# Patch attention, two delta-rule layers and a block-quantized feed-forward over image tokens

A Trainium2 kernel in raw Bass, and a series of changes to it. Each change is traced through the code, then its result is given.

The kernel runs one instruction stream per engine, and named semaphores order the streams; `EACH` gives by how much a per-layer semaphore rises in one of the two layers. The tensor engine writes matmul results into the eight banks of `ps`, and the scalar and vector engines read them out into SBUF. Inside `layer`, masked products of keys and queries go through `ps` into `apm`, a five-level loop builds a triangular inverse in `ttc` through banks 0 to 3, and banks 4 to 7 then carry the solves and the output. `keep_clock(bank, n)` issues `n` matmuls of constants into columns 0 to 319 of a bank; they carry no increment and nobody wants their result. The vector engine also runs `quantize`, which rounds blocks of 16 values, scaled by their largest, to 0, 0.5, 1, 1.5, 2, 3, 4 or 6 with a sign.

## The inputs

The reference program's inputs, by name, type and shape:

~~~text
x: float32 [64, 3, 84, 84]
L0_tok_pixel_masks: float32 [4, 1, 168, 168]
L0_tok_conv_w: float32 [256, 3, 14, 14]
L0_tok_class_emb: float32 [256]
L0_tok_la_ln_q_g: float32 [256]
L0_tok_la_ln_q_b: float32 [256]
L0_tok_la_wq: float32 [256, 256]
L0_tok_la_ln_kv_g: float32 [256]
L0_tok_la_ln_kv_b: float32 [256]
L0_tok_la_wkv: float32 [256, 512]
L0_tok_la_proj_w: float32 [256, 256]
L0_tok_la_proj_b: float32 [256]
L0_tok_ga_ln_q_g: float32 [256]
L0_tok_ga_ln_q_b: float32 [256]
L0_tok_ga_wq: float32 [256, 256]
L0_tok_ga_ln_kv_g: float32 [256]
L0_tok_ga_ln_kv_b: float32 [256]
L0_tok_ga_wkv: float32 [256, 512]
L0_tok_ga_proj_w: float32 [256, 256]
L0_tok_ga_proj_b: float32 [256]
L0_tok_mod_w: float32 [256, 256]
L0_tok_mod_b: float32 [256]
L0_attn_Wq: float32 [2, 256, 256]
L0_attn_Wk: float32 [2, 256, 256]
L0_attn_Wv: float32 [2, 256, 256]
L0_attn_Wb: float32 [2, 256, 8]
L0_attn_Wo: float32 [2, 256, 256]
L0_attn_onorm_w: float32 [2, 32]
L0_attn_norm1_w: float32 [2, 256]
L0_attn_norm2_w: float32 [2, 256]
L0_attn_Wg: float32 [2, 256, 1408]
L0_attn_Wd: float32 [2, 704, 256]
L0_attn_final_norm_w: float32 [256]
L0_ffn_w_gate: float32 [704, 256]
L0_ffn_w_up: float32 [704, 256]
L0_ffn_w_down: float32 [256, 704]
~~~

## The kernel

This version passes the check below. Parts that the changes do not touch are left out, as marked.

~~~python
from contextlib import ExitStack
import concourse.bass as bass
from concourse import mybir
ALU = mybir.AluOpType
ACT = mybir.ActivationFunctionType
AX = mybir.AxisListType
F32 = mybir.dt.float32
I32 = mybir.dt.int32
P = 128
C = 256
CH = C // P
H = 8
DH = C // H
HP = P // DH
IMGS = 64
SLOTS = 5
NT = IMGS * SLOTS
NW = 4 * IMGS
NP_ = 9
KC, KP = 5, 118
GRP = 3 * P
LAYERS = 2
INTER = 704
FC = 6
HALVES = 2
NG = 20
PJ = 5
NB = NG // 2
EPS_LN, EPS_RMS = 1e-5, 1e-6
SCALE = C ** -0.5
(V_CLS, V_LQG, V_LQB, V_LKG, V_LKB, V_LPB, V_GQG, V_GQB, V_GKG, V_GKB, V_GPB, V_MB, V_N1, V_N2, V_FW,
 V_ON) = (0, 2, 4, 6, 8, 10, 12, 14, 16, 18, 20, 22, 24, 28, 32, 34)
NVEC = 36
T_KV, T_Q, T_PR, T_GQ, T_GKV, T_GP, T_MOD = 0, 1024, 1536, 2048, 2560, 3584, 4096
NTW = 4608
L_Q, L_K, L_VB, L_B, L_O, L_G, L_D = 0, 512, 1024, 1552, 1568, 2080, 4896
NLW = 6432
K_ID, K_BLK, K_AP, K_IC, K_LV = 0, 128, 256, 384, 416
NK = 576
LEVELS = 5
NBW = INTER // 16
ROUND_HALF, ROUND_ONE, ROUND_TWO = 1.5 * 2 ** 22, 1.5 * 2 ** 23, 1.5 * 2 ** 24
TIE_DOWN = 1.0 - 2.0 ** -22
def build(nc, xp, cw_d, vec_d, wt_d, wl_d, wf_d, cst_d, out):
    ctx = ExitStack()
    with ctx:
        def sb(name, shape, dt=F32):
            return ctx.enter_context(nc.sbuf_tensor(name, shape, dt))
        class Names:
            pass
        vec = sb("vec", [P, NVEC])
        cst = sb("cst", [P, NK])
        cwb = sb("cwb", [P, 2 * KC * C])
        cmean = sb("cmean", [KP, KC])
# ... lines 55 to 125 left out
        h1 = sb("h1", [P, 3, C])
        xn = pf[:, 0:3 * C].rearrange("p (t n) -> p t n", t=3)
        stt = sb("stt", [P, 3, 6])
        mv = sb("mv", [P, 3, 2])
        rs3 = sb("rs3", [P, 3])
        xqT = pf[:, 3 * C:3 * C + CH * NT].rearrange("p (c n) -> p c n", c=CH)
        hh = big[:, 0:3 * INTER].rearrange("p (t n) -> p t n", t=3)
        sgu = big[:, 3 * INTER:4 * INTER]
        hqT = big[:, 3072:3072 + FC * NT].rearrange("p (i n) -> p i n", i=FC)
        qa = sb("qa", [P, 3, 48 * 16])
        qs = sb("qs", [P, 4, 48])
        ps = ctx.enter_context(nc.psum_tensor("ps", [P, 8, 512], F32))
        def bank32(b, r):
            return ps[r, b, 0:NT].rearrange("p (g n) -> p g n", n=32)
        def both(x, q):
            return x[32 * q:32 * q + 32, :, :].rearrange("p (a g) n -> p a (g n)", a=2)
        ident = cst[:, K_ID:K_ID + P]
        blk = cst[:, K_BLK:K_BLK + P]
        map_ = cst[:, K_AP:K_AP + P]
        ic = cst[:, K_IC:K_IC + 32]
        wkv = wt[:, T_KV:T_KV + 1024].rearrange("p (c n) -> p c n", c=CH)
        gwkv = wt[:, T_GKV:T_GKV + 1024].rearrange("p (c n) -> p c n", c=CH)
        def tw(at):
            return wt[:, at:at + 512].rearrange("p (c n) -> p c n", c=CH)
        def lw(at, n=C, c=CH):
            return wl[:, at:at + c * n].rearrange("p (c n) -> p c n", c=c)
# ... lines 152 to 154 left out
        wd = lw(L_D, C, FC)
        once = """cw vecs consts tokw ffnw cwc wkvg ones conv copied squared xsum red_mm red mean_mm centered
            csq var_mm rstd lnq q_mm q kv_mm k_used v_kept stat_mm rk score softmax attn vprod agg aggr_t aggT
            proj_mm loc kvb_mm kvb cls_mm cls_c cls_v cls_n gq_mm u ga_mean ga_c ga_sq ga_var ga_rs ga_n ga_s ga_max
            ga_e ga_sum ga_gv ga_agg ga_proj h0 mod_mm x_mean x_c x_sq x_var x_rs wq wq_t wqT
            zeros fin_sq fin_ms fin_rs fin_y h1_t h1 stats rs3 xn xq xq_t xqT gu_mm gate hh hq hq_t hqT
            out_mm outs stored"""
        EACH = {
            "lwa": 16, "lwb": 16, "x": 4, "n_sq": 2, "n_ms": 2, "n_rs": 4, "h": 4, "k_mm": 1, "q2_mm": 1, "bt_mm": 1,
            "v_mm": 1, "silu": 10, "ss_mm": 2, "rkq": 4, "kq": 5, "wbx": 1, "ap_mm": 3, "ap": 3, "y_mm": 2 * LEVELS, "y": 2 * (LEVELS - 1),
            "z_mm": 2 * (LEVELS - 1), "t": 4 * LEVELS, "u1_mm": 2, "u1": 1, "u1_two": 1, "r_mm": 2, "b2": 2, "u2_mm": 2, "u2": 1, "u2_two": 1,
            "o_mm": 1, "osq": 1, "oss": 1, "ors": 2, "on": 1, "o_t": 1, "oT": 3, "wo_mm": 2, "up_mm": FC, "sg": FC,
            "act": FC, "dn_mm": 2,
        }
        S = {n: ctx.enter_context(nc.semaphore("s_" + n)) for n in (*once.split(), *EACH)}
        s_x = [ctx.enter_context(nc.semaphore(f"s_patches{g}")) for g in range(6)]
        s_dq = ctx.enter_context(nc.semaphore("s_quant_step"))
        blk_ = ctx.enter_context(nc.Block())
        def load_layer(sp, l, what):
            if what == 0:
                sp.dma_start(wl[:, 0:L_G], wl_d[l, :, 0:L_G]).then_inc(S["lwa"], 16)
            else:
                sp.dma_start(wl[:, L_G:NLW], wl_d[l, :, L_G:NLW]).then_inc(S["lwb"], 16)
        @blk_.sync
        def _(sp):
            sp.dma_start(cw[:, :, :], cw_d).then_inc(S["cw"], 16)
            sp.dma_start(xg[:, 0], xp[0]).then_inc(s_x[0], 16)
            sp.dma_start(vec[:, :], vec_d).then_inc(S["vecs"], 16)
            sp.dma_start(cst[:, :], cst_d).then_inc(S["consts"], 16)
            sp.dma_start(xg[:, 1], xp[1]).then_inc(s_x[1], 16)
            sp.dma_start(wt[:, :], wt_d).then_inc(S["tokw"], 16)
# ... lines 186 to 204 left out
        def _(pool):
            nc.gpsimd.memset(ones[:, :], 1.0 / C).then_inc(S["ones"], 1)
            nc.gpsimd.memset(h1[:, 2, :], 0.0).then_inc(S["zeros"], 1)
            n = 0
            for g in range(6):
                pool.wait_ge(s_x[g], 16)
                hf = g // 3
                for a in range(3):
# ... lines 213 to 216 left out
                    if n and not (g % 3 == 0 and a == 1):
                        pool.wait_ge(S["xsum"], n)
                    nc.gpsimd.tensor_tensor(xs[:, hf], old, new, ALU.add).then_inc(S["xsum"], 1)
                    n += 1
            pool.wait_ge(S["attn"], 1)
# ... lines 222 to 227 left out
            for l in range(LAYERS):
# ... lines 229 to 231 left out
                nc.gpsimd.tensor_copy(wbx[:, :, :, :].rearrange("p c h d -> p (c h) d"),
                                      wb.rearrange("p c h -> p (c h)").unsqueeze(2).broadcast_to([P, CH * H, DH])
                                      ).then_inc(S["wbx"], 1)
        def rsqrt(act_, out_, in_, sem, eps, scale=1.0, k=None, layer=None):
            nc.scalar.activation(out_, in_, ACT.Ln, bias=eps, scale=scale).then_inc(S[sem], 1)
            act_.wait_ge(S[sem], k if layer is None else EACH[sem] * layer + k)
            nc.scalar.activation(out_, out_, ACT.Exp, scale=-0.5).then_inc(S[sem], 1)
        @blk_.scalar
        def _(act_):
            nc.scalar.preload_act_table_set("natural_log_exp_and_others")
            def square_group(g):
                if g == 3:
                    act_.wait_ge(S["stat_mm"], 1)
                for c in range(CH):
                    act_.wait_ge(S["copied"], 2 * g + c + 1)
                    nc.scalar.activation(sq[:, c, g % 3 * GRP:(g % 3 + 1) * GRP], pecT[:, c, g * GRP:(g + 1) * GRP],
                                         ACT.Square).then_inc(S["squared"], 1)
# ... lines 249 to 258 left out
            def red_sq(hf):
                if hf:
                    act_.wait_ge(S["var_mm"], hf)
                act_.wait_ge(S["centered"], hf + 1)
                nc.scalar.activation(redq[:, :, :], redc[:, :, :], ACT.Square).then_inc(S["csq"], 1)
            def red_rs(hf):
                act_.wait_ge(S["var_mm"], hf + 1)
                if hf:
                    act_.wait_ge(S["lnq"], 4 * hf)
                rsqrt(act_, rsr[:, :], ps[:, 5, 128:256], "rstd", EPS_LN, k=2 * hf + 1)
            def q_copy(hf):
                act_.wait_ge(S["q_mm"], hf + 1)
                nc.scalar.copy(q_sb[:, hf, :], ps[:, 5, 256:512]).then_inc(S["q"], 1)
            def rk_half(hf):
                act_.wait_ge(S["stat_mm"], hf + 1)
                rsqrt(act_, rk[:, hf, :], ps[:, 7 - hf, 0:NP_], "rk", EPS_LN, k=2 * hf + 1)
            def keep_v(un):
                hf, uu = divmod(un, 5)
                n = min(2, NP_ - 2 * uu)
                act_.wait_ge(S["kv_mm"], un + 1)
                nc.scalar.copy(v_sb[:, hf, 2 * uu:2 * uu + n, :],
                               ps[:, 2 + un % 2, 0:n * C].rearrange("p (n c) -> p n c", n=n)
                               ).then_inc(S["v_kept"], 1)
# ... lines 282 to 326 left out
            def norm(l, half):
                act_.wait_ge(S["x"], EACH["x"] * l + 2 + 2 * half)
                nc.scalar.activation(sqx[:, :, :], xT[:, :, :], ACT.Square).then_inc(S["n_sq"], 1)
                act_.wait_ge(S["n_ms"], EACH["n_ms"] * l + half + 1)
                rsqrt(act_, rs[:, :], ps[:, 0, 0:NT], "n_rs", EPS_RMS, k=2 * half + 1, layer=l)
            def layer(l):
                norm(l, 0)
                nc.scalar.preload_act_table_set("silu_and_others")
                act_.wait_ge(S["k_mm"], EACH["k_mm"] * l + 1)
                nc.scalar.activation(skq[:, 0], ps[:, 1:3, 0:NT], ACT.Silu).then_inc(S["silu"], 1)
                act_.wait_ge(S["q2_mm"], EACH["q2_mm"] * l + 1)
                nc.scalar.activation(skq[:, 1], ps[:, 3:5, 0:NT], ACT.Silu).then_inc(S["silu"], 1)
                for a in range(2):
                    act_.wait_ge(S["silu"], EACH["silu"] * l + a + 1)
                    nc.scalar.activation(kqsq[:, a], skq[:, a], ACT.Square).then_inc(S["silu"], 1)
                act_.wait_ge(S["bt_mm"], EACH["bt_mm"] * l + 1)
                nc.scalar.activation(bt[:, :, :], ps[:, 5:7, 0:NT], ACT.Tanh, scale=0.5).then_inc(S["silu"], 1)
                act_.wait_ge(S["v_mm"], EACH["v_mm"] * l + 1)
                for pj0, n, src in ((0, 2, ps[:, 7, 0:264]), (2, 2, ps[:, 0, 0:264]), (4, 1, ps[:, 7, 264:396])):
                    s = src.rearrange("p (j n) -> p j n", j=n)
                    dst = vs[:, 4 * pj0:4 * pj0 + 4 * n, :].rearrange("p (j h) d -> p j (h d)", j=n)
                    last = nc.scalar.activation(dst, s[:, :, 0:P], ACT.Silu)
                    if pj0 < 4:
                        last.then_inc(S["silu"], 1)
                    last = nc.scalar.activation(tb[:, 4 * pj0:4 * pj0 + 4 * n].rearrange("p (j h) -> p j h", j=n),
                                                s[:, :, P:P + 4], ACT.Tanh, scale=0.5)
                    last.then_inc(S["silu"], 1)
                nc.scalar.preload_act_table_set("natural_log_exp_and_others")
                for a in range(2):
                    act_.wait_ge(S["ss_mm"], EACH["ss_mm"] * l + a + 1)
                    rsqrt(act_, rkq[:, a], ps[:, 1 + 2 * a:3 + 2 * a, 0:NT], "rkq", EPS_RMS, k=2 * a + 1, layer=l)
                for lev in range(1, LEVELS):
                    for b in range(2):
                        act_.wait_ge(S["y_mm"], EACH["y_mm"] * l + 2 * lev + b + 1)
                        if lev > 1:
                            act_.wait_ge(S["z_mm"], EACH["z_mm"] * l + 2 * (lev - 2) + b + 1)
                        nc.scalar.copy(yc[:, NB * b:NB * (b + 1), :], bank32(b, slice(0, P))).then_inc(S["y"], 1)
                act_.wait_ge(S["u1_mm"], EACH["u1_mm"] * l + 1)
                nc.scalar.copy(both(uc, 0), ps[0:32, 4:6, 0:NT]).then_inc(S["u1"], 1)
                act_.wait_ge(S["u2_mm"], EACH["u2_mm"] * l + 1)
                nc.scalar.copy(both(uc, 1), ps[32:64, 4:6, 0:NT]).then_inc(S["u2"], 1)
                act_.wait_ge(S["o_mm"], EACH["o_mm"] * l + 1)
                nc.scalar.activation(osq[:, :, :].rearrange("p (a g) n -> p a (g n)", a=2), ps[:, 6:8, 0:NT],
                                     ACT.Square).then_inc(S["osq"], 1)
                act_.wait_ge(S["oss"], EACH["oss"] * l + 1)
                rsqrt(act_, oss[:, :], oss[:, :], "ors", EPS_RMS, scale=1.0 / DH, k=1, layer=l)
                norm(l, 1)
                nc.scalar.preload_act_table_set("silu_and_others")
                for i in range(FC):
                    act_.wait_ge(S["up_mm"], EACH["up_mm"] * l + i + 1)
                    if i >= 2:
                        act_.wait_ge(S["act"], EACH["act"] * l + i - 1)
                    if i < FC - 1:
                        nc.scalar.activation(sg[:, i % 2, :], ps[:, i % 3, 0:NT], ACT.Silu).then_inc(S["sg"], 1)
                    else:
                        nc.scalar.activation(sg[64:P, i % 2, :], ps[0:64, i % 3, 0:NT], ACT.Silu).then_inc(S["sg"], 1)
# ... lines 383 to 416 left out
        def _(dve):
            v = nc.vector
            steps = [0]
            def step(ins):
                steps[0] += 1
                ins.then_inc(s_dq, 1)
                dve.wait_ge(s_dq, steps[0])
            def quantize(src, nb, done):
                p = src.shape[0]
                s3 = src.rearrange("p (b n) -> p b n", n=16)
                am, scl, ri = (qs[0:p, k, 0:nb] for k in range(3))
                a, r1, r2 = (qa[0:p, k, 0:16 * nb] for k in range(3))
                def each(x):
                    return x.unsqueeze(2).broadcast_to([p, nb, 16])
                step(v.tensor_reduce(am, s3, AX.X, ALU.max, apply_absolute_value=True))
                step(v.tensor_scalar(scl, am, 1.0 / 6.0, 1e-12, ALU.mult, ALU.max))
                step(v.reciprocal(ri, scl))
                step(v.tensor_scalar(ri, ri, TIE_DOWN, None, ALU.mult))
                step(v.tensor_tensor(r1.rearrange("p (b n) -> p b n", n=16), s3, each(ri), ALU.mult))
                step(v.tensor_scalar(a.bitcast(I32), r1.bitcast(I32), 0x7FFFFFFF, None, ALU.bitwise_and))
                step(v.tensor_scalar(r2, a, 2.0, 4.0, ALU.max, ALU.min))
                v.tensor_scalar(r1, a, 2.0, ROUND_HALF, ALU.min, ALU.add)
                step(v.tensor_scalar(r2, r2, ROUND_ONE, ROUND_ONE, ALU.add, ALU.subtract))
                step(v.tensor_scalar(a, a, 4.0, ROUND_TWO, ALU.max, ALU.add))
                step(v.scalar_tensor_tensor(r2, r1, ROUND_HALF, r2, ALU.subtract, ALU.add))
                step(v.scalar_tensor_tensor(r2, a, ROUND_TWO + 6.0, r2, ALU.subtract, ALU.add))
                step(v.scalar_tensor_tensor(a.bitcast(I32), src.bitcast(I32), -0x80000000, r2.bitcast(I32),
                                            ALU.bitwise_and, ALU.bitwise_or))
                v.tensor_tensor(s3, a.rearrange("p (b n) -> p b n", n=16), each(scl), ALU.mult).then_inc(S[done], 1)
                dve.wait_ge(S[done], quantized.setdefault(done, 0) + 1)
                quantized[done] += 1
            quantized = {}
            dve.wait_ge(S["cw"], 16)
            v.tensor_reduce(cmean[:, :], cw[:, :, :], AX.X, ALU.add).then_inc(S["cwc"], 1)
            dve.wait_ge(S["cwc"], 1)
            v.tensor_scalar(cmean[:, :], cmean[:, :], 1.0 / C, None, ALU.mult).then_inc(S["cwc"], 1)
            dve.wait_ge(S["cwc"], 2)
            v.tensor_tensor(cwc[:, :, :], cw[:, :, :], cmean[:, :].unsqueeze(2).broadcast_to([KP, KC, C]),
                            ALU.subtract).then_inc(S["cwc"], 1)
            def copy_group(g):
                for c in range(CH):
                    i = 2 * g + c
                    dve.wait_ge(S["conv"], i + 1)
                    v.tensor_copy(pecT[:, c, g * GRP:(g + 1) * GRP], ps[:, i % 4, 0:GRP]).then_inc(S["copied"], 1)
# ... lines 461 to 467 left out
            v.tensor_scalar(clsv[:, 0:2], vec[:, V_CLS:V_CLS + 2], ps[:, 7, 0:1], None,
                            ALU.subtract).then_inc(S["cls_c"], 1)
            copy_group(1)
            dve.wait_ge(S["ffnw"], 16)
# ... lines 472 to 478 left out
            dve.wait_ge(S["cls_n"], 2)
            v.tensor_tensor(clsv[:, 6:8], clsv[:, 6:8], vec[:, V_GQB:V_GQB + 2], ALU.add).then_inc(S["cls_n"], 1)
            quantize(wf[:, INTER:2 * INTER], NBW, "wq")
            dve.wait_ge(S["gq_mm"], 1)
# ... lines 483 to 485 left out
            v.tensor_reduce(u[:, :, :].rearrange("p c h -> p (c h)"),
                            prod[:, :, :].rearrange("p c (h d) -> p (c h) d", h=H), AX.X, ALU.add).then_inc(S["u"], 1)
            copy_group(3)
            def red_a(hf):
                cols = slice(hf * P, (hf + 1) * P)
                dve.wait_ge(S["red_mm"], hf + 1)
                v.tensor_scalar(redT[:, :, cols], ps[:, 4, 0:C].rearrange("p (c n) -> p c n", c=2), 1.0 / NP_, None,
                                ALU.mult).then_inc(S["red"], 1)
            def red_b(hf):
                cols = slice(hf * P, (hf + 1) * P)
                dve.wait_ge(S["mean_mm"], hf + 1)
                dve.wait_ge(S["red"], hf + 1)
                v.tensor_tensor(redc[:, :, :], redT[:, :, cols],
                                ps[:, 5, 0:P].unsqueeze(1).broadcast_to([P, CH, P]), ALU.subtract
                                ).then_inc(S["centered"], 1)
            def red_c(hf):
# ... lines 502 to 509 left out
                for c in range(CH):
                    v.tensor_scalar(lnq[:, c, :], lnq[:, c, :], vec[:, V_LQB + c:V_LQB + c + 1], None,
                                    ALU.add).then_inc(S["lnq"], 1)
            ku = [0]
            def k_signal(ins):
                ku[0] += 1
                ins.then_inc(S["k_used"], 1)
            def scores_bias(hf):
                dve.wait_ge(S["q"], hf + 1)
                dve.wait_ge(S["kvb"], 1)
                if ku[0]:
                    dve.wait_ge(S["k_used"], ku[0])
                else:
                    dve.wait_ge(S["u"], 3)
                k_signal(v.tensor_tensor(prod[:, 0, :], q_sb[:, hf, :], kvb[:, 0:C], ALU.mult))
                dve.wait_ge(S["k_used"], ku[0])
                k_signal(v.tensor_reduce(qkb[:, hf, :], prod[:, 0, :].rearrange("p (h d) -> p h d", h=H), AX.X,
                                         ALU.add))
# ... lines 528 to 539 left out
            def softmax_a(hf):
                def nh(x):
                    return x.unsqueeze(1).broadcast_to([P, NP_, H])
# ... lines 543 to 547 left out
                dve.wait_ge(S["softmax"], 5 * hf + 1)
                v.tensor_tensor(s, s, nh(qkb[:, hf, :]), ALU.add).then_inc(S["k_used"], 1)
                ku[0] += 1
                dve.wait_ge(S["k_used"], ku[0])
                v.tensor_reduce(mx[:, :], s.rearrange("p n h -> p h n"), AX.X, ALU.max).then_inc(S["softmax"], 1)
                dve.wait_ge(S["softmax"], 5 * hf + 2)
                v.tensor_tensor(s, s, nh(mx[:, :]), ALU.subtract).then_inc(S["softmax"], 1)
            def softmax_b(hf):
                def nh(x):
                    return x.unsqueeze(1).broadcast_to([P, NP_, H])
                s = sc[:, hf]
                dve.wait_ge(S["score"], hf + 1)
                v.tensor_reduce(sm[:, :], s.rearrange("p n h -> p h n"), AX.X, ALU.add).then_inc(S["softmax"], 1)
                dve.wait_ge(S["softmax"], 5 * hf + 4)
                v.reciprocal(sm[:, :], sm[:, :]).then_inc(S["softmax"], 1)
# ... lines 563 to 567 left out
            def gather(hf):
# ... lines 569 to 576 left out
                if hf:
                    dve.wait_ge(S["aggr_t"], 1)
                v.tensor_reduce(agg[:, :], vv.rearrange("p n c -> p c n"), AX.X, ALU.add).then_inc(S["agg"], 1)
                dve.wait_ge(S["agg"], 2 * hf + 1)
                v.tensor_tensor(agg[:, :], agg[:, :], kvb[:, C:2 * C], ALU.add).then_inc(S["agg"], 1)
            def local(hf):
                dve.wait_ge(S["aggr_t"], hf + 1)
                if hf:
                    dve.wait_ge(S["proj_mm"], hf)
                v.tensor_copy(aggT[:, :, :], ps[:, 4, 0:C].rearrange("p (c n) -> p c n", c=2)).then_inc(S["aggT"], 1)
                dve.wait_ge(S["proj_mm"], hf + 1)
                cols = slice(hf * P, (hf + 1) * P)
                for c in range(CH):
                    v.scalar_tensor_tensor(locT[:, c, cols], ps[:, 5, c * P:(c + 1) * P],
                                           vec[:, V_LPB + c:V_LPB + c + 1], redT[:, c, cols], ALU.add, ALU.add
                                           ).then_inc(S["loc"], 1)
# ... lines 593 to 630 left out
            v.tensor_tensor(lga[:, :, :], locT[:, :, :], ps[:, 0, 0:NW].unsqueeze(1).broadcast_to([P, CH, NW]),
                            ALU.subtract).then_inc(S["ga_c"], 1)
            quantize(wf[:, 5 * INTER:6 * INTER], NBW, "wq")
            dve.wait_ge(S["ga_rs"], 2)
# ... lines 635 to 639 left out
            for c in range(CH):
                v.tensor_scalar(lga[:, c, :], lga[:, c, :], vec[:, V_GKB + c:V_GKB + c + 1], None,
                                ALU.add).then_inc(S["ga_n"], 1)
            gs = ps[:, 2, :].rearrange("p (j w t) -> p j w t", j=CH, w=4)
            gvp = ps[:, 3, :].rearrange("p (j w t) -> p j w t", j=CH, w=4)
            dve.wait_ge(S["ga_s"], 1)
            v.tensor_reduce(gmx[:, :, :], gs.rearrange("p j w t -> p j t w"), AX.X, ALU.max).then_inc(S["ga_max"], 1)
            dve.wait_ge(S["ga_max"], 1)
            v.tensor_tensor(ge[:, :, :, :], gs, gmx[:, :, :].unsqueeze(2).broadcast_to([P, CH, 4, IMGS]),
                            ALU.subtract).then_inc(S["ga_max"], 1)
            dve.wait_ge(S["mod_mm"], 1)
            for j in range(CH):
                v.tensor_scalar(hT0[:, j, 0:NW], ps[:, 6, j * NW:(j + 1) * NW], vec[:, V_MB + j:V_MB + j + 1], None,
                                ALU.add).then_inc(S["h0"], 1)
            dve.wait_ge(S["ga_e"], 1)
            v.tensor_reduce(gsum[:, :, :], ge[:, :, :, :].rearrange("p j w t -> p j t w"), AX.X, ALU.add
# ... lines 656 to 668 left out
            for j in range(CH):
                v.tensor_scalar(hT0[:, j, NW:NT], ps[:, 7, j * IMGS:(j + 1) * IMGS], vec[:, V_CLS + j:V_CLS + j + 1],
                                vec[:, V_GPB + j:V_GPB + j + 1], ALU.add, ALU.add).then_inc(S["h0"], 1)
            dve.wait_ge(S["x_mean"], 1)
            dve.wait_ge(S["h0"], 4)
            v.tensor_tensor(xT[:, :, :], hT0[:, :, :], ps[:, 0, 0:NT].unsqueeze(1).broadcast_to([P, CH, NT]),
                            ALU.subtract).then_inc(S["x_c"], 1)
            dve.wait_ge(S["x_rs"], 2)
            dve.wait_ge(S["x_c"], 1)
            for c in range(CH):
                v.tensor_tensor(xT[:, c, :], xT[:, c, :], rs[:, :], ALU.mult).then_inc(S["x"], 1)
            def normed(l, half, at):
                dve.wait_ge(S["n_rs"], EACH["n_rs"] * l + 2 * half + 2)
                dve.wait_ge(S["x"], EACH["x"] * l + 2 + 2 * half)
                for c in range(CH):
                    w = vec[:, at + 2 * l + c:at + 2 * l + c + 1]
                    v.scalar_tensor_tensor(hT[:, c, :], xT[:, c, :], w, rs[:, :], ALU.mult, ALU.mult
                                           ).then_inc(S["h"], 1)
            def layer(l):
                normed(l, 0, V_N1)
                dve.wait_ge(S["silu"], EACH["silu"] * l + 10)
                v.scalar_tensor_tensor(bv[:, :, :], tb.unsqueeze(2).broadcast_to([P, NG, DH]), 1.0, vs[:, :, :],
                                       ALU.add, ALU.mult).then_inc(S["kq"], 1)
                dve.wait_ge(S["rkq"], EACH["rkq"] * l + 2)
                v.tensor_tensor(kh[:, :, :], skq[:, 0], rkq[:, 0], ALU.mult).then_inc(S["kq"], 1)
# ... lines 694 to 699 left out
                for i, (pj, n) in enumerate(((0, 2), (2, 2), (4, 1))):
                    b = 4 * (i % 2)
                    dve.wait_ge(S["ap_mm"], EACH["ap_mm"] * l + i + 1)
                    v.tensor_tensor(apm[:, 4 * pj:4 * (pj + n), :].rearrange("p (j h) n -> p h j n", h=HP),
                                    ps[:, b:b + 4, 0:n * P].rearrange("p h (j n) -> p h j n", j=n),
                                    map_.unsqueeze(1).unsqueeze(1).broadcast_to([P, HP, n, P]), ALU.mult
                                    ).then_inc(S["ap"], 1)
                dve.wait_ge(S["kq"], EACH["kq"] * l + 5)
                for lev in range(LEVELS):
                    m = cst[:, K_LV + 32 * lev:K_LV + 32 * lev + 32].bitcast(I32)
                    for b in range(2):
# ... lines 711 to 714 left out
                        else:
                            dve.wait_ge(S["z_mm"], EACH["z_mm"] * l + 2 * (lev - 1) + b + 1)
                            dve.wait_ge(S["t"], EACH["t"] * l + i - 2)
                        v.copy_predicated(tc_[:, g, :], m.unsqueeze(1).broadcast_to([P, NB, 32]),
                                          bank32(b if lev == 0 else 2 + b, slice(0, P))).then_inc(S["t"], 1)
                        dve.wait_ge(S["t"], EACH["t"] * l + i + 1)
                        v.transpose(ttc[:, g, :].rearrange("p g n -> p (g n)"),
                                    tc_[:, g, :].rearrange("p g n -> p (g n)")).then_inc(S["t"], 1)
                dve.wait_ge(S["u1_mm"], EACH["u1_mm"] * l + 2)
                v.tensor_copy(both(uc, 2), ps[64:96, 4:6, 0:NT]).then_inc(S["u1_two"], 1)
                for a in range(2):
                    dve.wait_ge(S["r_mm"], EACH["r_mm"] * l + a + 1)
                    q = 2 * a + 1
                    v.tensor_tensor(both(bv, q), both(bv, q), ps[32 * q:32 * q + 32, 6:8, 0:NT], ALU.add
                                    ).then_inc(S["b2"], 1)
                dve.wait_ge(S["u2_mm"], EACH["u2_mm"] * l + 2)
                v.tensor_copy(both(uc, 3), ps[96:128, 4:6, 0:NT]).then_inc(S["u2_two"], 1)
                dve.wait_ge(S["osq"], EACH["osq"] * l + 1)
                v.tensor_reduce(oss[:, :], osq[:, :, :], AX.X, ALU.add).then_inc(S["oss"], 1)
                dve.wait_ge(S["ors"], EACH["ors"] * l + 2)
                v.tensor_tensor(osb[:, :, :].rearrange("p (a g) n -> p a g n", a=2),
                                ps[:, 6:8, 0:NT].rearrange("p a (g n) -> p a g n", n=32),
                                oss[:, :].rearrange("p (a g) -> p a g", a=2).unsqueeze(3).broadcast_to([P, 2, NB, DH]),
                                ALU.mult).then_inc(S["on"], 1)
                dve.wait_ge(S["o_t"], EACH["o_t"] * l + 1)
                onw = vec[:, V_ON + l:V_ON + l + 1]
# ... lines 741 to 745 left out
                for j in range(CH):
                    dve.wait_ge(S["wo_mm"], EACH["wo_mm"] * l + j + 1)
                    v.tensor_tensor(xT[:, j, :], xT[:, j, :], ps[:, 3 + j, 0:NT], ALU.add).then_inc(S["x"], 1)
                normed(l, 1, V_N2)
                for i in range(FC):
# ... lines 751 to 754 left out
                for j in range(CH):
                    dve.wait_ge(S["dn_mm"], EACH["dn_mm"] * l + j + 1)
                    v.tensor_tensor(xT[:, j, :], xT[:, j, :], ps[:, 6 + j, 0:NT], ALU.add).then_inc(S["x"], 1)
            for l in range(LAYERS):
                layer(l)
# ... lines 760 to 764 left out
            dve.wait_ge(S["fin_y"], 2)
            v.tensor_tensor(hT0[:, :, :], hT0[:, :, :], xT[:, :, :], ALU.add).then_inc(S["fin_y"], 1)
            dve.wait_ge(S["h1"], 2)
            for p in range(3):
# ... lines 769 to 794 left out
        def _(pe):
            mm = nc.tensor.matmul
            def norm_sum(out_, src, weights):
                for c in range(CH):
                    last = mm(out_, weights, src[:, c], start=(c == 0), stop=(c == CH - 1))
                return last
            def conv(g):
                pe.wait_ge(s_x[g], 16)
                for c in range(CH):
                    i = 2 * g + c
                    if i >= 4:
                        pe.wait_ge(S["copied"], i - 3)
                    for k in range(KC):
                        last = mm(ps[:, i % 4, 0:GRP], cwc[:, k, c * P:(c + 1) * P], xg[:, g, k, :],
                                  start=(k == 0), stop=(k == KC - 1))
                    last.then_inc(S["conv"], 1)
            def red(hf):
                pe.wait_ge(S["xsum"], 8 * hf + 8)
                if hf:
                    pe.wait_ge(S["red"], hf)
                for c in range(CH):
                    for k in range(KC):
                        last = mm(ps[:, 4, c * P:(c + 1) * P], cw[:, k, c * P:(c + 1) * P], xs[:, hf, k, :],
                                  start=(k == 0), stop=(k == KC - 1))
                last.then_inc(S["red_mm"], 1)
            def red_mean(hf):
                pe.wait_ge(S["red"], hf + 1)
                if hf:
                    pe.wait_ge(S["q"], hf)
                norm_sum(ps[:, 5, 0:P], redT[:, :, hf * P:(hf + 1) * P], ones[:, :]).then_inc(S["mean_mm"], 1)
            def red_var(hf):
                pe.wait_ge(S["csq"], hf + 1)
                norm_sum(ps[:, 5, P:2 * P], redq[:, :, :], ones[:, :]).then_inc(S["var_mm"], 1)
            def query(hf):
                pe.wait_ge(S["lnq"], 4 * hf + 4)
                for c in range(CH):
                    last = mm(ps[:, 5, C:2 * C], lnq[:, c, :], tw(T_Q)[:, c, :], start=(c == 0), stop=(c == CH - 1))
                last.then_inc(S["q_mm"], 1)
            def stat(hf):
                pe.wait_ge(S["squared"], 6 * hf + 6)
                for t in range(NP_):
                    for c in range(CH):
                        last = mm(ps[:, 7 - hf, t:t + 1], sq[:, c, t * P:(t + 1) * P], ones[:, 0:1],
                                  start=(c == 0), stop=(c == CH - 1))
                last.then_inc(S["stat_mm"], 1)
# ... lines 840 to 852 left out
            K_AT = [2 + 2 * (un + 1) + (4 if un >= 5 else 0) for un in range(10)]
            pe.wait_ge(S["cwc"], 3)
            conv(0)
            pe.wait_ge(S["ones"], 1)
            pe.wait_ge(S["vecs"], 16)
            norm_sum(ps[:, 7, 0:1], vec[:, V_CLS:V_CLS + 2].unsqueeze(2), ones[:, :]).then_inc(S["cls_mm"], 1)
            conv(1)
            pe.wait_ge(S["cls_v"], 1)
            norm_sum(ps[:, 7, 8:9], clsv[:, 2:4].unsqueeze(2), ones[:, :]).then_inc(S["cls_mm"], 1)
            pe.wait_ge(S["tokw"], 16)
            for c in range(CH):
# ... lines 864 to 896 left out
            def to_channels(hf):
                pe.wait_ge(S["agg"], 2 * hf + 2)
                if hf:
                    pe.wait_ge(S["aggT"], hf)
                else:
                    pe.wait_ge(S["red"], 2)
                for c in range(CH):
                    last = nc.tensor.transpose(ps[:, 4, c * P:(c + 1) * P], agg[:, c * P:(c + 1) * P], ident)
                last.then_inc(S["aggr_t"], 1)
# ... lines 906 to 923 left out
            pe.wait_ge(S["k_used"], K_AT[8])
            norm_sum(ps[:, 0, 0:NW], locT[:, :, :], ones[:, :]).then_inc(S["ga_mean"], 1)
            pe.wait_ge(S["k_used"], K_AT[9])
            pe.wait_ge(S["v_kept"], 10)
            pe.wait_ge(S["ga_sq"], 1)
            norm_sum(ps[:, 1, 0:NW], lga2[:, :, :], ones[:, :]).then_inc(S["ga_var"], 1)
            pe.wait_ge(S["rk"], 4)
            for j in range(CH):
# ... lines 932 to 973 left out
            pe.wait_ge(S["h0"], 4)
            norm_sum(ps[:, 0, 0:NT], hT0[:, :, :], ones[:, :]).then_inc(S["x_mean"], 1)
            pe.wait_ge(S["x_sq"], 1)
            norm_sum(ps[:, 1, 0:NT], sqx[:, :, :], ones[:, :]).then_inc(S["x_var"], 1)
            pe.wait_ge(S["wqT"], 10)
            pe.wait_ge(S["x_rs"], 1)
            def norm(l, half):
                pe.wait_ge(S["n_sq"], EACH["n_sq"] * l + half + 1)
                norm_sum(ps[:, 0, 0:NT], sqx[:, :, :], ones[:, :]).then_inc(S["n_ms"], 1)
            def keep_clock(bank, n):
                for _ in range(n):
                    mm(ps[:, bank, 0:NT], ones[:, :], cst[:, 0:NT], start=True, stop=True)
            def project_to(bank, w, j):
                for c in range(CH):
                    last = mm(ps[:, bank, 0:NT], w(c, j), hT[:, c, :], start=(c == 0), stop=(c == CH - 1))
                return last
            def layer(l):
                pe.wait_ge(S["lwa"], 16 * l + 16)
                pe.wait_ge(S["consts"], 16)
                if l:
                    pe.wait_ge(S["x"], EACH["x"] * l + 2)
                norm(l, 0)
                pe.wait_ge(S["x"], EACH["x"] * l + 2)
                keep_clock(7, 4)
                pe.wait_ge(S["h"], EACH["h"] * l + 2)
                for at, b, name in ((L_K, 1, "k_mm"), (L_Q, 3, "q2_mm")):
                    for j in range(CH):
                        last = project_to(b + j, lambda c, j: lw(at)[:, c, j * P:(j + 1) * P], j)
                    last.then_inc(S[name], 1)
                pe.wait_ge(S["wbx"], EACH["wbx"] * l + 1)
                for j in range(CH):
                    last = project_to(5 + j, lambda c, j: wbx[:, c, HP * j:HP * (j + 1), :].rearrange(
                        "p h d -> p (h d)"), j)
# ... lines 1007 to 1012 left out
                for a in range(2):
                    for c in range(CH):
                        last = mm(ps[64 * a:64 * a + 64, 7, 264:396], hT[:, c, NW:NT], wvb[:, c, a, :],
                                  start=(c == 0), stop=(c == CH - 1))
                last.then_inc(S["v_mm"], 1)
                for a in range(2):
                    pe.wait_ge(S["silu"], EACH["silu"] * l + a + 3)
                    for j in range(CH):
                        last = mm(ps[:, 1 + 2 * a + j, 0:NT], blk, kqsq[:, a, j, :], start=True, stop=True)
                    last.then_inc(S["ss_mm"], 1)
                pe.wait_ge(S["silu"], EACH["silu"] * l + 5)
                keep_clock(5, 8)
                pe.wait_ge(S["kq"], EACH["kq"] * l + 4)
                pe.wait_ge(S["silu"], EACH["silu"] * l + 10)
                for pj in range(PJ):
                    if pj == 4:
                        pe.wait_ge(S["ap"], EACH["ap"] * l + 1)
                    for a in range(2):
                        sq_, j = (2 * (pj // 2) + a, pj % 2) if pj < 4 else (4, a)
                        for h in range(HP):
                            r = slice(DH * h, DH * h + DH)
                            at = slice(IMGS * sq_, IMGS * sq_ + IMGS)
                            last = mm(ps[64 * a:64 * a + 64, 4 * (pj // 2 % 2) + h, P * (pj % 2):P * (pj % 2) + P],
                                      kh[r, j, at], kbq[r, :, j, at], start=True, stop=True)
                    if pj != 0 and pj != 2:
                        last.then_inc(S["ap_mm"], 1)
                pe.wait_ge(S["ap"], EACH["ap"] * l + 3)
                pe.wait_ge(S["kq"], EACH["kq"] * l + 5)
                for lev in range(LEVELS):
                    for b in range(2):
                        if lev:
                            pe.wait_ge(S["t"], EACH["t"] * l + 2 * (2 * (lev - 1) + b + 1))
                        for k in range(NB):
                            for q in range(4):
                                r = slice(32 * q, 32 * q + 32)
                                own = slice(32 * (q % 2), 32 * (q % 2) + 32)
                                last = mm(ps[r, b, 32 * k:32 * k + 32], apm[r, NB * b + k, own],
                                          tc_[r, NB * b + k, :] if lev else ic[r, :], start=True, stop=True)
                        last.then_inc(S["y_mm"], 1)
                    for b in range(2):
                        if lev:
                            pe.wait_ge(S["y"], EACH["y"] * l + 2 * (lev - 1) + b + 1)
                            for k in range(NB):
                                for q in range(4):
                                    r = slice(32 * q, 32 * q + 32)
                                    last = mm(ps[r, 2 + b, 32 * k:32 * k + 32], ttc[r, NB * b + k, :],
                                              yc[r, NB * b + k, :], start=True, stop=True)
                            last.then_inc(S["z_mm"], 1)
                def solve(q, rhs):
                    r = slice(32 * q, 32 * q + 32)
                    for g in range(NG):
                        last = mm(ps[r, 4 + g // NB, 32 * (g % NB):32 * (g % NB) + 32], ttc[r, g, :], rhs[r, g, :],
                                  start=True, stop=True)
                    return last
                pe.wait_ge(S["t"], EACH["t"] * l + 4 * LEVELS)
                for a in range(2):
                    solve(2 * a, bv).then_inc(S["u1_mm"], 1)
                for a in range(2):
                    pe.wait_ge(S["u1_two" if a else "u1"], l + 1)
                    for g in range(NG):
                        last = mm(ps[64 * a + 32:64 * a + 64, 6 + g // NB, 32 * (g % NB):32 * (g % NB) + 32],
                                  apm[64 * a:64 * a + 32, g, 32:64], uc[64 * a:64 * a + 32, g, :],
                                  start=True, stop=True)
                    last.then_inc(S["r_mm"], 1)
                for a in range(2):
                    pe.wait_ge(S["b2"], EACH["b2"] * l + a + 1)
                    solve(2 * a + 1, bv).then_inc(S["u2_mm"], 1)
                pe.wait_ge(S["b2"], EACH["b2"] * l + 2)
                for a in range(2):
                    pe.wait_ge(S["u2_two" if a else "u2"], l + 1)
                    r = slice(64 * a, 64 * a + 64)
                    for g in range(NG):
                        last = mm(ps[r, 6 + g // NB, 32 * (g % NB):32 * (g % NB) + 32], apm[r, g, 64:P], uc[r, g, :],
                                  start=True, stop=True)
                last.then_inc(S["o_mm"], 1)
                pe.wait_ge(S["on"], EACH["on"] * l + 1)
                for pj in range(PJ):
                    o_ = ps[:, 1, P * pj:P * pj + P] if pj < 4 else ps[:, 2, 0:P]
                    last = nc.tensor.transpose(o_, osb[:, 4 * pj:4 * pj + 4, :].rearrange("p g n -> p (g n)"), ident)
# ... lines 1092 to 1122 left out
            pe.wait_ge(S["fin_sq"], 1)
            norm_sum(ps[:, 0, 0:NT], sqx[:, :, :], ones[:, :]).then_inc(S["fin_ms"], 1)
            pe.wait_ge(S["fin_y"], 3)
            for p in range(3):
# ... lines 1127 to 1183 left out
def kernel(**inputs):
# ... lines 1185 to 1187 left out
    def a(name):
        return np.asarray(inputs[name])
    def rows(w, chunks):
        return w.reshape(chunks, P, -1).transpose(1, 0, 2).reshape(P, -1)
# ... lines 1192 to 1198 left out
    def vector(w):
        return w.reshape(CH, P).T
# ... lines 1201 to 1206 left out
    cols += [np.tile(a("L0_attn_onorm_w")[l], HP)[:, None] for l in range(LAYERS)]
# ... lines 1208 to 1224 left out
    for name, arr in arrays.items():
        arrays[name] = np.ascontiguousarray(arr)
        args.append(nc.dram_tensor(name, arr.shape, F32, kind="ExternalInput").ap())
    out = nc.dram_tensor("out", (IMGS, SLOTS, C), F32, kind="ExternalOutput").ap()
# ... lines 1229 to 1232 left out
~~~

## The check

Each version is built for the chip and then run in the instruction-level simulator with its race detector on. The run must end, and the outputs must be finite and agree with the reference within bounds. A version can fail by a data race (a PSUM bank conflict among them), a semaphore race, a deadlock, NaN or inf, wrong values, a read of memory that it has not written, or a refusal by the build. The simulator fills memory that was never written with NaN and refuses most reads of bytes that still belong to an earlier tile.

## Change 1, to the kernel above

~~~diff
--- before.py
+++ after.py
@@ -990,11 +990,7 @@
             def layer(l):
                 pe.wait_ge(S["lwa"], 16 * l + 16)
                 pe.wait_ge(S["consts"], 16)
-                if l:
-                    pe.wait_ge(S["x"], EACH["x"] * l + 2)
                 norm(l, 0)
-                pe.wait_ge(S["x"], EACH["x"] * l + 2)
-                keep_clock(7, 4)
                 pe.wait_ge(S["h"], EACH["h"] * l + 2)
                 for at, b, name in ((L_K, 1, "k_mm"), (L_Q, 3, "q2_mm")):
                     for j in range(CH):
@@ -1020,8 +1016,6 @@
                     for j in range(CH):
                         last = mm(ps[:, 1 + 2 * a + j, 0:NT], blk, kqsq[:, a, j, :], start=True, stop=True)
                     last.then_inc(S["ss_mm"], 1)
-                pe.wait_ge(S["silu"], EACH["silu"] * l + 5)
-                keep_clock(5, 8)
                 pe.wait_ge(S["kq"], EACH["kq"] * l + 4)
                 pe.wait_ge(S["silu"], EACH["silu"] * l + 10)
                 for pj in range(PJ):
~~~

The change removes both `keep_clock` calls from the tensor engine's `layer`, along with the waits on `x` and on `silu` at 5 that stood beside them. Two things are to be checked: whether the `n_sq` wait inside `norm` orders its write of bank 0 after every earlier access to that bank, and whether the `kq` and `silu` waits before the `pj` loop cover all earlier reads of banks 4 to 7.

`norm(l, 0)` still waits for `n_sq` at 2l + 1. That increment sits on a scalar-engine `Square` issued only once `x` reaches 4l + 2, the same count as in the deleted waits. Layer 0 needs 2, and both multiplications by `rs` that raise `x` follow `dve.wait_ge(S["x_c"], 1)`, so the `x_c` read of bank 0 is over. Layer 1 needs 6: two initial, two after `wo_mm`, two after `dn_mm`. Printed vector reads of bank 0 precede those last adds, and the `Silu` reads precede the `Square`, each on a strict FIFO queue. Bank 0 is free.

Before the `pj` loop the deleted wait asked `silu` for 10l + 5, while 10l + 10 remains. Ten counts cover the reads of bank 4 (second), banks 5 and 6 (fifth) and bank 7 (the last `Tanh`, behind the uncounted `Silu`). The `Ln` over banks 3 and 4 comes after all ten on the scalar queue, so the deleted wait never covered it, and the `kq` wait is untouched. The deleted matmuls carried no increment, so no other count moves.

Verdict: it passes the check.

Result: the version passed the check.

## Change 2, to the kernel above

~~~diff
--- before.py
+++ after.py
@@ -39,7 +39,7 @@
 NK = 576
 LEVELS = 5
 NBW = INTER // 16
-ROUND_HALF, ROUND_ONE, ROUND_TWO = 1.5 * 2 ** 22, 1.5 * 2 ** 23, 1.5 * 2 ** 24
+ROUND_HALF = 1.5 * 2 ** 22
 TIE_DOWN = 1.0 - 2.0 ** -22
 def build(nc, xp, cw_d, vec_d, wt_d, wl_d, wf_d, cst_d, out):
     ctx = ExitStack()
@@ -132,7 +132,7 @@
         hh = big[:, 0:3 * INTER].rearrange("p (t n) -> p t n", t=3)
         sgu = big[:, 3 * INTER:4 * INTER]
         hqT = big[:, 3072:3072 + FC * NT].rearrange("p (i n) -> p i n", i=FC)
-        qa = sb("qa", [P, 3, 48 * 16])
+        qa = sb("qa", [P, 2, 48 * 16])
         qs = sb("qs", [P, 4, 48])
         ps = ctx.enter_context(nc.psum_tensor("ps", [P, 8, 512], F32))
         def bank32(b, r):
@@ -425,24 +425,19 @@
                 p = src.shape[0]
                 s3 = src.rearrange("p (b n) -> p b n", n=16)
                 am, scl, ri = (qs[0:p, k, 0:nb] for k in range(3))
-                a, r1, r2 = (qa[0:p, k, 0:16 * nb] for k in range(3))
+                r, m = (qa[0:p, k, 0:16 * nb] for k in range(2))
                 def each(x):
                     return x.unsqueeze(2).broadcast_to([p, nb, 16])
                 step(v.tensor_reduce(am, s3, AX.X, ALU.max, apply_absolute_value=True))
                 step(v.tensor_scalar(scl, am, 1.0 / 6.0, 1e-12, ALU.mult, ALU.max))
                 step(v.reciprocal(ri, scl))
                 step(v.tensor_scalar(ri, ri, TIE_DOWN, None, ALU.mult))
-                step(v.tensor_tensor(r1.rearrange("p (b n) -> p b n", n=16), s3, each(ri), ALU.mult))
-                step(v.tensor_scalar(a.bitcast(I32), r1.bitcast(I32), 0x7FFFFFFF, None, ALU.bitwise_and))
-                step(v.tensor_scalar(r2, a, 2.0, 4.0, ALU.max, ALU.min))
-                v.tensor_scalar(r1, a, 2.0, ROUND_HALF, ALU.min, ALU.add)
-                step(v.tensor_scalar(r2, r2, ROUND_ONE, ROUND_ONE, ALU.add, ALU.subtract))
-                step(v.tensor_scalar(a, a, 4.0, ROUND_TWO, ALU.max, ALU.add))
-                step(v.scalar_tensor_tensor(r2, r1, ROUND_HALF, r2, ALU.subtract, ALU.add))
-                step(v.scalar_tensor_tensor(r2, a, ROUND_TWO + 6.0, r2, ALU.subtract, ALU.add))
-                step(v.scalar_tensor_tensor(a.bitcast(I32), src.bitcast(I32), -0x80000000, r2.bitcast(I32),
-                                            ALU.bitwise_and, ALU.bitwise_or))
-                v.tensor_tensor(s3, a.rearrange("p (b n) -> p b n", n=16), each(scl), ALU.mult).then_inc(S[done], 1)
+                step(v.tensor_tensor(r.rearrange("p (b n) -> p b n", n=16), s3, each(ri), ALU.mult))
+                step(v.tensor_scalar(m.bitcast(I32), r.bitcast(I32), 0x7F800000, None, ALU.bitwise_and))
+                step(v.tensor_scalar(m, m, 1.0, ROUND_HALF, ALU.max, ALU.mult))
+                step(v.tensor_tensor(r, r, m, ALU.add))
+                step(v.tensor_tensor(r, r, m, ALU.subtract))
+                v.tensor_tensor(s3, r.rearrange("p (b n) -> p b n", n=16), each(scl), ALU.mult).then_inc(S[done], 1)
                 dve.wait_ge(S[done], quantized.setdefault(done, 0) + 1)
                 quantized[done] += 1
             quantized = {}
@@ -1036,6 +1031,8 @@
                                       kh[r, j, at], kbq[r, :, j, at], start=True, stop=True)
                     if pj != 0 and pj != 2:
                         last.then_inc(S["ap_mm"], 1)
+                pe.wait_ge(S["ap"], EACH["ap"] * l + 2)
+                keep_clock(6, 4)
                 pe.wait_ge(S["ap"], EACH["ap"] * l + 3)
                 pe.wait_ge(S["kq"], EACH["kq"] * l + 5)
                 for lev in range(LEVELS):
~~~

The change rewrites the rounding in `quantize` to use two scratch rows and an offset of 1.5 times a power of two, and adds a wait on `ap` with `keep_clock(6, 4)`. Two things are to be checked: whether adding and subtracting `m` rounds every `r`, of either sign, to the value the old steps gave, and whether all reads of bank 6 are over once `ap` reaches 2 in the layer.

`ri` is 6 over the block maximum, lowered by `TIE_DOWN`, so `r` stays within 6. Raw-bit mode takes the immediate as a bit pattern (the Trainium skill, "DVE: scalar operands, raw-bit mode, write accounting and state across instructions"), so 0x7F800000 leaves the power of two at or below |r|. After `max` 1 and the product, `m` is 1.5·2^22 below 2, 1.5·2^23 below 4 and 1.5·2^24 above, where fp32 spacing is 0.5, 1 and 2. Adding `r` of either sign stays in that binade, and `m` is an even multiple of the spacing, so ties fall alike for both signs. The old steps summed three clamped roundings with these spacings, less 6. Values agree; a negative rounding to zero only loses its sign.

Bank 6 is read by `Tanh`, covered by `silu` at 10l + 10, and by the masked multiply at i = 1, where `b` is 4. That multiply gives the second `ap` increment, and the vector queue is FIFO. The third multiply reads banks 0 to 3. At 3l + 2 bank 6 has no reader left.

Verdict: it passes the check.

Result: the version passed the check.

## Change 3, to the kernel above

~~~diff
--- before.py
+++ after.py
@@ -1049,6 +1049,7 @@
                                 last = mm(ps[r, b, 32 * k:32 * k + 32], apm[r, NB * b + k, own],
                                           tc_[r, NB * b + k, :] if lev else ic[r, :], start=True, stop=True)
                         last.then_inc(S["y_mm"], 1)
+                        keep_clock(6, 1)
                     for b in range(2):
                         if lev:
                             pe.wait_ge(S["y"], EACH["y"] * l + 2 * (lev - 1) + b + 1)
@@ -1058,6 +1059,7 @@
                                     last = mm(ps[r, 2 + b, 32 * k:32 * k + 32], ttc[r, NB * b + k, :],
                                               yc[r, NB * b + k, :], start=True, stop=True)
                             last.then_inc(S["z_mm"], 1)
+                            keep_clock(6, 1)
                 def solve(q, rhs):
                     r = slice(32 * q, 32 * q + 32)
                     for g in range(NG):
~~~

The change adds one `keep_clock(6, 1)` matmul after each `y_mm` group and each `z_mm` group of the level loop. Two things are to be checked: whether the `ap` wait before the loop puts every earlier read of bank 6 ahead of these writes, and whether the `r_mm` matmuls overwrite every column of bank 6 that is read after the loop.

Two instructions of a layer read bank 6 before the level loop: the `Tanh` over `ps[:, 5:7, 0:NT]`, which gives the fifth `silu` increment, and the masked multiply at i = 1, which reads banks 4 to 7. The tensor engine passed `silu` at 10l + 10 before the `pj` loop. `ap` at 3l + 3 needs all three masked multiplies finished. In the loop `y_mm` groups use banks 0 and 1 and `z_mm` groups banks 2 and 3, and their readers touch only those. No read of bank 6 is open.

The `r_mm` matmuls run over 20 groups of 32 columns, ten per bank, so they fill columns 0 to 319 of bank 6 on partitions 32 to 63 and 96 to 127. The `b2` adds read exactly those, at q = 1 and 3. The `o_mm` matmuls then rewrite all 128 partitions before the `osq` read. All use `start=True`, which overwrites. Matmuls complete in program order (the Trainium skill, "TensorE: Matmul & The Clock Gate"), so no clock-keeping write lands later than these.

Verdict: it passes the check.

Result: the version passed the check.

## Change 4, on top of change 2

~~~diff
--- before.py
+++ after.py
@@ -39,7 +39,7 @@
 NK = 576
 LEVELS = 5
 NBW = INTER // 16
-ROUND_HALF = 1.5 * 2 ** 22
+ROUND_HALF, ROUND_ONE, ROUND_TWO = 1.5 * 2 ** 22, 1.5 * 2 ** 23, 1.5 * 2 ** 24
 TIE_DOWN = 1.0 - 2.0 ** -22
 def build(nc, xp, cw_d, vec_d, wt_d, wl_d, wf_d, cst_d, out):
     ctx = ExitStack()
@@ -132,7 +132,7 @@
         hh = big[:, 0:3 * INTER].rearrange("p (t n) -> p t n", t=3)
         sgu = big[:, 3 * INTER:4 * INTER]
         hqT = big[:, 3072:3072 + FC * NT].rearrange("p (i n) -> p i n", i=FC)
-        qa = sb("qa", [P, 2, 48 * 16])
+        qa = sb("qa", [P, 3, 48 * 16])
         qs = sb("qs", [P, 4, 48])
         ps = ctx.enter_context(nc.psum_tensor("ps", [P, 8, 512], F32))
         def bank32(b, r):
@@ -1031,8 +1031,6 @@
                                       kh[r, j, at], kbq[r, :, j, at], start=True, stop=True)
                     if pj != 0 and pj != 2:
                         last.then_inc(S["ap_mm"], 1)
-                pe.wait_ge(S["ap"], EACH["ap"] * l + 2)
-                keep_clock(6, 4)
                 pe.wait_ge(S["ap"], EACH["ap"] * l + 3)
                 pe.wait_ge(S["kq"], EACH["kq"] * l + 5)
                 for lev in range(LEVELS):
@@ -1046,6 +1044,7 @@
                                 last = mm(ps[r, b, 32 * k:32 * k + 32], apm[r, NB * b + k, own],
                                           tc_[r, NB * b + k, :] if lev else ic[r, :], start=True, stop=True)
                         last.then_inc(S["y_mm"], 1)
+                        keep_clock(6, 2)
                     for b in range(2):
                         if lev:
                             pe.wait_ge(S["y"], EACH["y"] * l + 2 * (lev - 1) + b + 1)
@@ -1055,6 +1054,7 @@
                                     last = mm(ps[r, 2 + b, 32 * k:32 * k + 32], ttc[r, NB * b + k, :],
                                               yc[r, NB * b + k, :], start=True, stop=True)
                             last.then_inc(S["z_mm"], 1)
+                            keep_clock(6, 2)
                 def solve(q, rhs):
                     r = slice(32 * q, 32 * q + 32)
                     for g in range(NG):
~~~

The change moves the clock-keeping matmuls of bank 6 from before the level loop to pairs after each `y_mm` and `z_mm` group, and restores the third row of `qa` and two constants. Two things are to be checked: whether bank 6 holds nothing still to be read while the level loop runs, and whether `quantize` stays correct with its two rows taken from the three-row `qa`.

Bank 6 is filled for the masked products by `pj` 2 and 3 and read by the multiply at i = 1, whose `b` is 4. The deleted wait for `ap` at 3l + 2 stood, with the deleted matmuls, directly before the one at 3l + 3, and the latter needs all three multiplies finished. The 36 new matmuls per layer, two behind each of ten `y_mm` and eight `z_mm` groups, come after it. In the loop the readers use `bank32(b, ...)` or `bank32(2 + b, ...)`, banks 0 to 3, and `solve` writes banks 4 and 5. The next use of bank 6 is `r_mm`, which overwrites columns 0 to 319 on the partitions that the `b2` adds read. `o_mm` then rewrites all partitions ahead of `osq`. Nothing live sits in bank 6.

`qa` is now [P, 3, 768], and `r` and `m` are `qa[0:p, k, 0:16 * nb]` for k = 0 and 1. Each row holds 48 blocks of 16, and `NBW` needs 44, so the rows stay disjoint. `quantize` never touches row 2, so it reads nothing unwritten there, and no step of it uses `ROUND_ONE` or `ROUND_TWO`.

Verdict: it passes the check.

Result: the version passed the check.

## Change 5, on top of change 3

~~~diff
--- before.py
+++ after.py
@@ -1036,6 +1036,7 @@
                                       kh[r, j, at], kbq[r, :, j, at], start=True, stop=True)
                     if pj != 0 and pj != 2:
                         last.then_inc(S["ap_mm"], 1)
+                keep_clock(6, 4)
                 pe.wait_ge(S["ap"], EACH["ap"] * l + 3)
                 pe.wait_ge(S["kq"], EACH["kq"] * l + 5)
                 for lev in range(LEVELS):
~~~

The change adds `keep_clock(6, 4)` between the `pj` loop and the existing wait for `ap` at 3. Two things are to be checked: whether the waits already passed by the tensor engine put the vector engine's masked read of banks 4 to 7 into `apm` ahead of these writes, and whether `r_mm` overwrites every column of bank 6 that is read later.

The masked multiply at i = 1 has `b` equal to 4, so it reads columns 0 to 255 of banks 4 to 7 on all partitions. It starts once `ap_mm` reaches 3l + 2, given by the last matmul of `pj` 3, and finishes with the second `ap` increment. On the tensor side, the waits passed by then are `kq` at 5l + 4 and `silu` at 10l + 10, both before bank 6 was filled, and `ap` at 3l + 1 inside `pj` 4, which covers only i = 0 on banks 0 to 3. After `pj` 4 come the four new matmuls, writing columns 0 to 319 of bank 6, and only then the wait for 3l + 3.

`r_mm` and `o_mm` do rewrite what is read of bank 6 later, so that place holds.

The first does not: while the vector engine still reads bank 6 into `apm`, the tensor engine may write the same bank in all four quadrants. Such a pair is not arbitrated (the Trainium skill, "PSUM — Partial Sum Buffer"). The read can return wrong data, and products not yet taken are overwritten by constants. Layer 0 already meets it.

Verdict: it fails with a data race.

Result: the version failed with a data race.

~~~text
PsumBankConflict: PSUM bank conflict (core 0): PE WRITE(ps) and the earlier DVE READ(ps) both use PSUM bank 6, partitions 0-31, and nothing orders them: the earlier instruction is DVE instruction #200 and engine PE is only synchronized with DVE instructions through #199. Two engines may not access one 2048-byte PSUM bank within the same 32-partition quadrant at the same time, reads included and whether or not their bytes overlap (here partitions 0-127 on DVE and 0-127 on PE): the bank is one single-ported RAM per partition and the hardware does not arbitrate. On trn2 the NEFF runs to completion and NRT reports TRAINIUM_NC_ERROR_TYPE_PSUM_COLLISION (NRT_EXEC_COMPLETED_WITH_ERR, code 1004), a colliding read can return corrupted data and a colliding Activation or DVE write is mostly dropped; measured for every pairing of a PE write, an Activation read or write and a DVE read or write in one block, clean across quadrants and across banks. Order the two with a semaphore wait, or put them on different banks. (neuron-cc's scheduler fences such pairs, in a pass concourse does not run; Tile serializes the accesses to each PSUM bank.)
[cut]
~~~
